# A change to a kernel

A Trainium2 kernel in Tile for eight cores. Each change is traced through the code before it is run; then its result is given, and at the end why.

## The inputs

From the reference program:

~~~python
kernel_name = 'mk_flamingo_gated_d1_seqx_r4_73050d'
~~~

The reference program's inputs, by name, type and shape, before any split over the cores:

~~~text
x: bfloat16 [8, 256, 512]
ctx_2048: bfloat16 [8, 256, 512]
g_xattn: bfloat16 [1]
g_ffn: bfloat16 [1]
L0_xattn_time_decay: bfloat16 [512]
L0_xattn_time_first: bfloat16 [512]
L0_ffn_Wg: bfloat16 [512, 4]
L0_ffn_bg: bfloat16 [4]
L0_ffn_W1: bfloat16 [4, 512, 2048]
L0_ffn_W2: bfloat16 [4, 2048, 512]
~~~

## The kernel

This version passes the check below.

~~~python
import ml_dtypes
import numpy as np
import concourse.bass as bass
from concourse import mybir
from concourse.libnrt import PhysicalAddress, get_dma_mask_from_physical, logical_to_physical_core_id
BF = mybir.dt.bfloat16
F32 = mybir.dt.float32
F16 = mybir.dt.float16
A = mybir.AluOpType
AF = mybir.ActivationFunctionType
GROUP = [list(range(8))]
EPS = 1e-5
CAP = 512
PASSES = 3
WARM0 = 14
SCALE = 1024.0
STEPS = [SCALE * 128.0 ** -(k + 1) for k in range(PASSES)]
MARK = 1024.0
CAPX = 40.0
def input_shard_spec():
    core = ("core_a", "core_b", "hbm")
    expert = ("core_a", "core_b")
    return {
        "x": (core, None, None),
        "ctx_2048": (core, None, None),
        "L0_ffn_W1": (expert, None, None),
        "L0_ffn_W2": (expert, None, None),
    }
def _consts():
    p = np.arange(128)
    f = np.zeros((128, 144), np.float32)
    f[:, 0:128] = np.eye(128)
    f[:, 128] = (p + 1) * STEPS[0]
    for q in range(4):
        f[:, 132 + q] = q * 128 + p
    f[:, 136:144] = [1 - (c % 2) * 256 for c in range(8)]
    b = np.full((128, 384), 1.0 / 512, np.float32)
    b[:, 0:128] = np.eye(128)
    b[:, 128:256] = -np.eye(128)
    h = np.zeros((128, 1536), np.float32)
    h[:, 0:128] = np.eye(128)
    h[:, 128:256] = (p[:, None] < p[None, :]).astype(np.float32) - 1.0 + MARK * np.eye(128)
    h[:, 256:384] = 1.0
    h[:, 384:640] = np.arange(1, 257) + MARK
    for k in range(PASSES):
        h[:, 640 + 128 * k : 768 + 128 * k] = STEPS[k]
        h[:, 1024 + 128 * k : 1152 + 128 * k] = (p + 1) * STEPS[k]
    s1 = np.zeros((32, 16, 128), np.float32)
    for j in range(16):
        s1[2 * j : 2 * j + 2, j] = 1.0
    s2 = np.zeros((32, 8, 2, 128), np.float32)
    for i in range(8):
        s2[i, i, 0] = 1.0
        s2[8 + i, i, 1] = 1.0
    sl = np.concatenate([s1.reshape(32, -1), s2.reshape(32, -1)], axis=1)
    return f, b.astype(ml_dtypes.bfloat16), h.astype(np.float16), sl.astype(np.float16)
def kernel(tc, ins, outs):
    nc = tc.nc
    x, ctx, out = ins["x"], ins["ctx_2048"], outs[0]
    W1, W2 = ins["L0_ffn_W1"], ins["L0_ffn_W2"]
    pid = nc.vector.partition_id()
    exp_id = nc.vector.snap(pid // 2)
    cf_np, cb_np, ch_np, sel_np = _consts()
    with tc.sbuf_pool(name="sb", bufs=1) as sb, tc.sbuf_pool(name="wk", bufs=2) as wk, tc.psum_pool(name="ps", bufs=1) as ps:
        count = [0]
        def bank(i, dt=F32, n=1):
            count[0] += 1
            return ps.tile([128, n * (512 if dt == F32 else 1024)], dt, name=f"bank{i}_{count[0]}", offset=i * 2048)
        def t(shape, dt, name):
            return sb.tile(shape, dt, name=name)
        V, S, P, T = nc.vector, nc.scalar, nc.gpsimd, nc.tensor
        S.preload_act_table_set("natural_log_exp_and_others")
        zz = t([128, 256], BF, "zz")
        V.memset(zz[:], 0.0)
        xb = t([128, 2, 512], BF, "xb")
        for a in range(2):
            nc.sync.dma_start(out=xb[:, a], in_=x[0][a * 128 : (a + 1) * 128])
        cf = t([128, 144], F32, "cf")
        nc.sync.dma_start(out=cf[:], in_=nc.inline_tensor(cf_np, name="cf_const")[:])
        cb = t([128, 384], BF, "cb")
        nc.sync.dma_start(out=cb[:], in_=nc.inline_tensor(cb_np, name="cb_const")[:])
        tdu = t([128, 2, 4], BF, "tdu")
        nc.sync.dma_start(out=tdu[:, 0], in_=ins["L0_xattn_time_decay"][:].rearrange("(p c) -> p c", c=4))
        nc.sync.dma_start(out=tdu[:, 1], in_=ins["L0_xattn_time_first"][:].rearrange("(p c) -> p c", c=4))
        wg = t([128, 4, 4], BF, "wg")
        nc.scalar.dma_start(out=wg[:], in_=ins["L0_ffn_Wg"][:].rearrange("(p c) e -> p c e", c=4))
        vb = t([128, 2, 512], BF, "vb")
        nc.scalar.dma_start(out=vb[:], in_=ctx[0].rearrange("(a p) f -> p a f", p=128))
        gb = t([128, 8], BF, "gb")
        P.dma_start(out=gb[:, 0:1], in_=ins["g_xattn"][:].partition_broadcast(128))
        P.dma_start(out=gb[:, 1:2], in_=ins["g_ffn"][:].partition_broadcast(128))
        P.dma_start(out=gb[:, 2:6], in_=ins["L0_ffn_bg"][:].partition_broadcast(128))
        ch = t([128, 1536], F16, "ch")
        nc.sync.dma_start(out=ch[:], in_=nc.inline_tensor(ch_np, name="ch_const")[:])
        sel = t([32, 4096], F16, "sel")
        nc.sync.dma_start(out=sel[:], in_=nc.inline_tensor(sel_np, name="sel_const")[:])
        w1 = t([128, 4, 2048], BF, "w1")
        w1v = W1[0].rearrange("(d p) h -> p d h", p=128)
        for h in range(2):
            nc.sync.dma_start(out=w1[:, :, h * 1024 : (h + 1) * 1024], in_=w1v[:, :, h * 1024 : (h + 1) * 1024])
        w2 = t([128, 16, 512], BF, "w2")
        w2v = W2[0].rearrange("(h p) d -> p h d", p=128)
        for h in range(2):
            nc.sync.dma_start(out=w2[:, h * 8 : (h + 1) * 8], in_=w2v[:, h * 8 : (h + 1) * 8])
        I32 = cf[:, 0:128]
        slotid = cf[:, 132:136]
        Ibf, nIbf, cb512 = cb[:, 0:128], cb[:, 128:256], cb[:, 256:384]
        Ih, Umark, ones, iota1 = ch[:, 0:128], ch[:, 128:256], ch[:, 256:384], ch[:, 384:640]
        stepm = [ch[:, 640 + 128 * k : 768 + 128 * k] for k in range(PASSES)]
        stepr = [ch[0:1, 1024 + 128 * k : 1152 + 128 * k] for k in range(PASSES)]
        sel1 = sel[:, 0:2048].rearrange("k (j m) -> k j m", j=16)
        sel2 = sel[:, 2048:4096].rearrange("k (i r m) -> k i r m", i=8, r=2)
        F = [t([128, 7, 256], BF, f"F{i}") for i in range(4)]
        epsc = t([128, 1], F32, "epsc")
        V.memset(epsc[:], EPS)
        ccap = t([128, 1], F32, "ccap")
        V.memset(ccap[:], CAPX)
        l8 = t([128, 2, 8], F32, "l8")
        V.memset(l8[:], -1e30)
        PP = t([128, 4, 257], BF, "PP")
        V.memset(PP[:, :, 0:1], -1e30)
        AA = t([128, 4, 257], F32, "AA")
        V.memset(AA[:, :, 0:1], 0.0)
        BB = t([128, 4, 257], F32, "BB")
        V.memset(BB[:, :, 0:1], 0.0)
        wg5 = t([128, 4, 5], F32, "wg5")
        V.memset(wg5[:, :, 4:5], 1.0 / 512)
        o512 = t([128, 128], F32, "o512")
        V.memset(o512[:], 1.0 / 512)
        order = {mybir.EngineType.DVE, mybir.EngineType.Activation, mybir.EngineType.PE}
        with tc.manual_schedule(engines=order):
            st1 = t([128, 2, 6], F32, "st1")
            mv1 = t([128, 2, 2], F32, "mv1")
            rs1 = t([128, 2], F32, "rs1")
            nm1 = t([128, 1], F32, "nm1")
            kf = t([128, 2, 512], F32, "kf")
            def rstd(a):
                S.activation(out=rs1[:, a : a + 1], in_=mv1[:, a, 1:2], func=AF.Ln, bias=epsc[:], scale=1.0)
                S.activation(out=rs1[:, a : a + 1], in_=rs1[:, a : a + 1], func=AF.Exp, scale=-0.5)
            for a in range(2):
                V.bn_stats(out=st1[:, a], in_=xb[:, a])
                V.bn_aggr(out=mv1[:, a], in_=st1[:, a])
                rstd(a)
            V.scalar_tensor_tensor(out=nm1[:], in0=mv1[:, 0, 0:1], scalar=-1.0, in1=rs1[:, 0:1], op0=A.mult, op1=A.mult)
            S.activation(out=kf[:, 0], in_=xb[:, 0], func=AF.Identity, scale=rs1[:, 0:1], bias=nm1[:])
            V.tensor_scalar(out=kf[:, 1], in0=xb[:, 1], scalar1=mv1[:, 1, 0:1], scalar2=rs1[:, 1:2], op0=A.subtract, op1=A.mult)
            wdec = t([128, 4], F32, "wdec")
            S.activation(out=wdec[:], in_=tdu[:, 0], func=AF.Exp)
            V.tensor_scalar(out=wdec[:], in0=wdec[:], scalar1=-1.0, scalar2=None, op0=A.mult)
            ucap = t([128, 4], F32, "ucap")
            V.tensor_scalar(out=ucap[:], in0=tdu[:, 1], scalar1=-1.0, scalar2=CAPX, op0=A.mult, op1=A.add)
            warmb = bank(7)
            def warm(n, dst):
                for _ in range(n):
                    T.matmul(dst, zz[:, 0:128], zz[:], start=True, stop=True)
            warm(WARM0, warmb[:, 0:256])
            kps = {}
            xps, vps = bank(2, BF), bank(3, BF)
            vT = t([128, 4, 256], BF, "vT")
            def tr_k(dst, c, start, stop):
                for a in range(2):
                    T.matmul(dst[:, a * 128 : (a + 1) * 128], kf[:, a, c:512:4], I32, start=start and a == 0, stop=stop and a == 1, is_transpose=True)
            for c in range(4):
                for a in range(2):
                    T.transpose(xps[:, c * 256 + a * 128 : c * 256 + a * 128 + 128], xb[:, a, c:512:4], Ibf)
            for c in range(4):
                for a in range(2):
                    T.transpose(vps[:, c * 256 + a * 128 : c * 256 + a * 128 + 128], vb[:, a, c:512:4], Ibf)
            tg = t([128, 2], F32, "tg")
            tgr = t([128, 2], F32, "tgr")
            bgf = t([128, 4], F32, "bgf")
            base = t([128, 1], F32, "base")
            sw = t([128, 4], F32, "sw")
            x2T = t([128, 4, 256], F32, "x2T")
            sq = t([128, 4, 256], F32, "sq")
            W = [dict() for _ in range(4)]
            def w_(c, nm):
                W[c][nm] = wk.tile([128, 256], F32, name=f"{nm}{c}", tag=nm)
                return W[c][nm]
            def kscan(c):
                kps[c] = bank(c % 2)
                tr_k(kps[c][:, 0:256], c, True, True)
                V.tensor_tensor_scan(out=PP[:, c, 1:257], data0=wdec[:, c : c + 1].to_broadcast([128, 256]), data1=kps[c][:, 0:256], initial=-1e30, op0=A.add, op1=A.max)
            def diffs(c):
                pprev, pcur = PP[:, c, 0:256], PP[:, c, 1:257]
                dz, zb = bank(4 + c % 2), bank(6 + c % 2)
                W[c]["dz"], W[c]["zb"] = dz, zb
                tr_k(dz[:, 0:256], c, True, False)
                tr_k(dz[:, 256:512], c, False, False)
                T.matmul(dz[:, 256:512], nIbf, pcur, start=False, stop=False)
                T.matmul(dz[:, 0:256], nIbf, pprev, start=False, stop=True)
                T.matmul(zb[:, 0:256], Ibf, pprev, start=True, stop=False)
                T.matmul(zb[:, 0:256], nIbf, pcur, start=False, stop=True)
            def copyv(c):
                S.copy(out=vT[:, c], in_=vps[:, c * 256 : (c + 1) * 256])
            def exps(c):
                dz, zb = W[c]["dz"], W[c]["zb"]
                e1, e2, ed, cl = (w_(c, n) for n in ("ea", "eb", "ed", "cl"))
                S.activation(out=e2[:], in_=dz[:, 256:512], func=AF.Exp)
                S.activation(out=e1[:], in_=zb[:, 0:256], func=AF.Exp, bias=wdec[:, c : c + 1])
                S.activation(out=cl[:], in_=dz[:, 0:256], func=AF.Relu, bias=ucap[:, c : c + 1], scale=-1.0)
                S.activation(out=ed[:], in_=cl[:], func=AF.Exp, bias=ccap[:], scale=-1.0)
            def evs(c):
                ev, num = w_(c, "ev"), w_(c, "num")
                P.tensor_tensor(out=ev[:], in0=W[c]["eb"][:], in1=vT[:, c], op=A.mult)
                P.tensor_tensor(out=num[:], in0=W[c]["ed"][:], in1=vT[:, c], op=A.mult)
            def scans(c):
                V.tensor_tensor_scan(out=BB[:, c, 1:257], data0=W[c]["ea"][:], data1=W[c]["eb"][:], initial=0.0, op0=A.mult, op1=A.add)
                V.tensor_tensor_scan(out=AA[:, c, 1:257], data0=W[c]["ea"][:], data1=W[c]["ev"][:], initial=0.0, op0=A.mult, op1=A.add)
            def dens(c, eng):
                den = w_(c, "den")
                eng.tensor_tensor(out=den[:], in0=W[c]["ed"][:], in1=BB[:, c, 0:256], op=A.add)
            def recs(c):
                ln, ri, den = w_(c, "ln"), w_(c, "ri"), W[c]["den"]
                S.activation(out=ln[:], in_=den[:], func=AF.Ln)
                S.activation(out=ri[:], in_=ln[:], func=AF.Exp, scale=-1.0)
            def fin(c):
                num = W[c]["num"]
                V.tensor_tensor(out=num[:], in0=num[:], in1=AA[:, c, 0:256], op=A.add)
                V.tensor_tensor(out=num[:], in0=num[:], in1=W[c]["ri"][:], op=A.mult)
                V.scalar_tensor_tensor(out=x2T[:, c], in0=num[:], scalar=tg[:, 0:1], in1=xps[:, c * 256 : (c + 1) * 256], op0=A.mult, op1=A.add)
            def stat(c):
                if c == 3:
                    S.activation(out=sq[:, c], in_=x2T[:, c], func=AF.Square)
                else:
                    P.tensor_tensor(out=sq[:, c], in0=x2T[:, c], in1=x2T[:, c], op=A.mult)
            def rpsx(c):
                for a in range(2):
                    T.matmul(rps[:, a * 8 : a * 8 + 5], x2T[:, c, a * 128 : (a + 1) * 128], wg5[:, c], start=(c == 0 and a == 0), stop=False)
            def rpsq(c):
                for a in range(2):
                    T.matmul(rps[:, a * 8 + 5 : a * 8 + 6], sq[:, c, a * 128 : (a + 1) * 128], o512[:, 0:1], start=False, stop=(c == 3 and a == 1))
            for c in range(4):
                copyv(c)
            statb = bank(3)
            rps = statb[:, 64:128]
            kscan(0)
            kscan(1)
            for c in range(4):
                T.matmul(statb[:, 0:4], cb512, wg[:, c], start=(c == 0), stop=(c == 3))
            diffs(0)
            exps(0)
            evs(0)
            diffs(1)
            V.tensor_copy(bgf[:], gb[:, 2:6])
            V.tensor_copy(sw[:], statb[:, 0:4])
            V.tensor_tensor(out=wg5[:, :, 0:4], in0=wg[:], in1=sw[:].unsqueeze(1).to_broadcast([128, 4, 4]), op=A.subtract)
            V.tensor_copy(base[:], cf[:, 136:144][:, bass.ds(pid, 1)])
            V.tensor_scalar(out=tg[:], in0=gb[:, 0:2], scalar1=2.0, scalar2=60.0, op0=A.mult, op1=A.min)
            V.tensor_scalar(out=tg[:], in0=tg[:], scalar1=-60.0, scalar2=None, op0=A.max)
            S.activation(out=tg[:], in_=tg[:], func=AF.Exp)
            scans(0)
            kscan(2)
            exps(1)
            evs(1)
            dens(0, P)
            recs(0)
            V.tensor_scalar(out=tg[:], in0=tg[:], scalar1=1.0, scalar2=None, op0=A.add)
            V.reciprocal(out=tgr[:], in_=tg[:])
            V.tensor_scalar(out=tg[:], in0=tgr[:], scalar1=-2.0, scalar2=1.0, op0=A.mult, op1=A.add)
            diffs(2)
            scans(1)
            kscan(3)
            fin(0)
            exps(2)
            evs(2)
            dens(1, P)
            recs(1)
            stat(0)
            scans(2)
            diffs(3)
            exps(3)
            evs(3)
            dens(2, P)
            recs(2)
            fin(1)
            stat(1)
            scans(3)
            dens(3, V)
            recs(3)
            fin(2)
            stat(2)
            fin(3)
            stat(3)
            wm = bank(6)
            xnp = [bank(0), bank(1)]
            def xtr(c):
                for a in range(2):
                    T.transpose(xnp[a][:, c:512:4], x2T[:, c, a * 128 : (a + 1) * 128], I32)
            warm(6, wm[:, 0:256])
            rpsx(0)
            xtr(0)
            rpsq(0)
            warm(11, wm[:, 0:256])
            rpsx(1)
            xtr(1)
            rpsq(1)
            warm(11, wm[:, 0:256])
            rpsx(2)
            xtr(2)
            rpsq(2)
            rpsx(3)
            rpsq(3)
            xtr(3)
            warm(30, wm[:, 0:256])
            rv = rps[:, 0:16].rearrange("p (a k) -> p a k", a=2)
            musq = t([128, 2], F32, "musq")
            S.activation(out=musq[:], in_=rv[:, :, 4], func=AF.Square)
            rs2 = t([128, 2], F32, "rs2")
            for a in range(2):
                V.tensor_scalar(out=rs2[:, a : a + 1], in0=rv[:, a, 5:6], scalar1=musq[:, a : a + 1], scalar2=0.0, op0=A.subtract, op1=A.max)
            S.activation(out=rs2[:], in_=rs2[:], func=AF.Ln, bias=epsc[:], scale=1.0)
            S.activation(out=rs2[:], in_=rs2[:], func=AF.Exp, scale=-0.5)
            for a in range(2):
                V.scalar_tensor_tensor(out=l8[:, a, 0:4], in0=rv[:, a, 0:4], scalar=rs2[:, a : a + 1], in1=bgf[:], op0=A.mult, op1=A.add)
            m8 = t([128, 2, 8], F32, "m8")
            for a in range(2):
                V.max(out=m8[:, a], in_=l8[:, a])
            D = t([128, 2, 5], F32, "D")
            V.tensor_tensor(out=D[:, :, 4:5], in0=m8[:, :, 1:2], in1=m8[:, :, 0:1], op=A.subtract)
            V.tensor_tensor(out=D[:, :, 0:4], in0=l8[:, :, 0:4], in1=m8[:, :, 0:1].to_broadcast([128, 2, 4]), op=A.subtract)
            nmu = t([128, 2], F32, "nmu")
            V.tensor_scalar(out=nmu[:], in0=rv[:, :, 4], scalar1=-1.0, scalar2=None, op0=A.mult)
            E = t([128, 2, 5], F32, "E")
            S.activation(out=E[:], in_=D[:], func=AF.Exp)
            M = t([128, 2, 4], F32, "M")
            M1 = t([128, 2, 4], F32, "M1")
            V.tensor_tensor(out=M[:], in0=l8[:, :, 0:4], in1=m8[:, :, 1:2].to_broadcast([128, 2, 4]), op=A.is_ge)
            V.tensor_scalar(out=M1[:], in0=M[:], scalar1=-1.0, scalar2=None, op0=A.add)
            dn = t([128, 2, 1], F32, "dn")
            V.tensor_scalar(out=dn[:], in0=E[:, :, 4:5], scalar1=1.0, scalar2=1.0 / SCALE, op0=A.add, op1=A.mult)
            V.tensor_tensor(out=M[:], in0=M[:], in1=E[:, :, 0:4], op=A.mult)
            V.reciprocal(out=dn[:], in_=dn[:])
            sc = t([128, 2, 4], F32, "sc")
            for a in range(2):
                V.scalar_tensor_tensor(out=sc[:, a], in0=M[:, a], scalar=dn[:, a], in1=M1[:, a], op0=A.mult, op1=A.add)
            sall = t([128, 8, 2, 4], F32, "sall")
            with tc.collective(replica_groups=GROUP, shared_outs=[sall[:]], sems=1) as cc:
                cc.remote_dma_broadcast_einops(sall[:], sc[:], remote_sem=cc.sems[0], repeat="R p a e -> S p R a e")
                cc.wait_inc(cc.sems[0], 16, acquire=[sall[:]])
            x2 = t([128, 2, 512], F32, "x2")
            xn = t([128, 2, 512], BF, "xn")
            nmr = t([128, 2], F32, "nmr")
            V.tensor_tensor(out=nmr[:], in0=nmu[:], in1=rs2[:], op=A.mult)
            for a in range(2):
                S.activation(out=xn[:, a], in_=xnp[a][:], func=AF.Identity, scale=rs2[:, a : a + 1], bias=nmr[:, a : a + 1])
            for a in range(2):
                S.copy(out=x2[:, a], in_=xnp[a][:])
            xall = t([128, 8, 2, 512], BF, "xall")
            with tc.collective(replica_groups=GROUP, shared_outs=[xall[:]], sems=1) as cc:
                cc.remote_dma_broadcast_einops(xall[:], xn[:], remote_sem=cc.sems[0], repeat="R p a f -> S p R a f")
                cc.wait_inc(cc.sems[0], 16, acquire=[xall[:]])
            so = sall[:, :, :, bass.ds(exp_id, 1)].rearrange("p r a o -> p r (a o)")
            pc = t([128, 8, 2, 2], F16, "pc")
            V.tensor_copy(pc[:, :, :, 0], so)
            V.tensor_tensor(out=pc[:, :, :, 1], in0=so, in1=pc[:, :, :, 0], op=A.subtract)
            pps = bank(2, F16)
            T.transpose(pps[0:32, 0:128], pc[:].rearrange("p r a k -> p (r a k)"), Ih)
            prow = t([32, 128], F16, "prow")
            V.tensor_copy(prow[:], pps[0:32, 0:128])
            rows = [bank(4, F32, 2), bank(6, F32, 2)]
            for j in range(16):
                T.matmul(rows[j // 8][:, (j % 8) * 128 : (j % 8) * 128 + 128], sel1[:, j], prow[:], start=True, stop=True)
            thr = cf[:, 128:129]
            tha = thr
            inds = []
            tbt = bank(3)
            wps = bank(0)
            scrD = t([128, 1024], BF, "scrD")
            scrA = t([128, 1024], BF, "scrA")
            for k in range(PASSES):
                cD = t([128, 1], F32, f"cD{k}")
                cA = t([128, 1], F32, f"cA{k}")
                V.tensor_scalar(out=scrD[:], in0=rows[0][:], scalar1=thr, scalar2=None, op0=A.is_ge, op1=A.add, accum_out=cD[:])
                S.activation(out=scrA[:], in_=rows[1][:], func=AF.Sign, bias=tha, scale=-1.0, accum_out=cA[:])
                ind = t([128, 1], F16, f"ind{k}")
                V.tensor_scalar(out=ind[:], in0=cD[:], scalar1=2.0, scalar2=cA[:], op0=A.mult, op1=A.is_ge)
                inds.append(ind)
                tb = tbt[:, k : k + 1]
                warm(10, wps[:, 0:256])
                last = k + 1 == PASSES
                if not last:
                    T.matmul(tb, stepr[k + 1], ones[0:1, 0:1], start=True, stop=False)
                for i in range(k + 1):
                    T.matmul(tb, stepm[i], inds[i][:], start=(last and i == 0), stop=(i == k))
                thr = tb
                if not last:
                    thb = t([128, 1], F32, f"thb{k}")
                    S.copy(out=thb[:], in_=tb)
                    tha = thb[:]
            S.activation(out=scrA[0:1, 0:1], in_=scrA[0:1, 0:1], func=AF.Gelu)
            mask = t([128, 16], F16, "mask")
            V.tensor_scalar(out=mask[:].rearrange("p (r a) -> p r a", a=2), in0=so, scalar1=thr, scalar2=None, op0=A.is_ge)
            warm(3, wps[:, 0:256])
            sps = bank(2)
            T.matmul(sps[:, 0:16], ones, mask[:], start=True, stop=True)
            T.matmul(sps[:, 16:32], Umark, mask[:], start=True, stop=True)
            warm(6, wps[:, 0:256])
            cum = t([128, 16], F32, "cum")
            V.tensor_tensor_scan(out=cum[:], data0=ones[:, 0:16], data1=sps[:, 0:16], initial=0.0, op0=A.mult, op1=A.add)
            val = t([128, 16], F32, "val")
            V.scalar_tensor_tensor(out=val[:], in0=cum[:], scalar=base[:], in1=sps[:, 16:32], op0=A.add, op1=A.add)
            vg = t([128, 16], F32, "vg")
            V.tensor_tensor(out=vg[:], in0=cum[:], in1=sps[:, 16:32], op=A.add)
            vall = t([128, 8, 8, 2], F32, "vall")
            with tc.collective(replica_groups=GROUP, shared_outs=[vall[:]], sems=1) as cc:
                cc.remote_dma_broadcast_einops(vall[:].rearrange("p r c a -> p r (c a)"), vg[:], remote_sem=cc.sems[0], repeat="R p f -> S p R f")
                cc.wait_inc(cc.sems[0], 16, acquire=[vall[:]])
            tps = [bank(4), bank(5)]
            ohs = []
            for j in range(16):
                oh = sb.tile([128, 256], BF, name=f"oh{j}")
                V.tensor_scalar(out=oh[:], in0=iota1, scalar1=val[:, j : j + 1], scalar2=None, op0=A.is_equal)
                ohs.append(oh)
            def disp(j):
                for dt in range(4):
                    T.matmul(tps[dt // 2][:, dt % 2 * 256 : dt % 2 * 256 + 256], xall[:, j // 2, j % 2, dt * 128 : (dt + 1) * 128], ohs[j][:], start=(j == 0 and dt % 2 == 0), stop=(j == 15 and dt % 2 == 1))
            for j in range(12):
                disp(j)
            tgs = t([128, 1], F32, "tgs")
            V.tensor_scalar(out=tgs[:], in0=tg[:, 1:2], scalar1=1.0 / SCALE, scalar2=None, op0=A.mult)
            pc2 = t([128, 2, 4, 2], F16, "pc2")
            V.tensor_scalar(out=pc2[:, 1], in0=sc[:].rearrange("p a e -> p e a"), scalar1=tgs[:], scalar2=None, op0=A.mult)
            V.tensor_scalar(out=pc2[:, 0], in0=vall[:, 0:8:2, bass.ds(pid, 1), :].rearrange("p e o a -> p e (o a)"), scalar1=-MARK, scalar2=None, op0=A.add)
            p2ps = bank(6, F16)
            T.transpose(p2ps[0:16, 0:128], pc2[:].rearrange("p k e a -> p (k e a)"), Ih)
            prow2 = t([16, 128], F16, "prow2")
            V.tensor_copy(prow2[:], p2ps[0:16, 0:128])
            for j in range(12, 16):
                disp(j)
            tok = [t([128, 2, 256], BF, f"tok{i}") for i in range(2)]
            S.copy(out=tok[0][:].rearrange("p c f -> p (c f)"), in_=tps[0][:])
            V.tensor_copy(tok[1][:].rearrange("p c f -> p (c f)"), tps[1][:])
            idr = t([128, 4, 256], F32, "idr")
            wr = t([128, 4, 256], F32, "wr")
            def crow(r, dst):
                rp = bank(0, F32, 2)
                for i in range(8):
                    T.matmul(rp[:, i * 128 : (i + 1) * 128], sel2[0:16, i, r], prow2[:], start=True, stop=True)
                V.tensor_copy(dst[:].rearrange("p e f -> p (e f)"), rp[:])
            C = []
            hT = t([128, 16, 256], BF, "hT")
            yps = {}
            def mm2(c, ht):
                for q in range(2):
                    T.matmul(yps[c][:, q * 128 : (q + 1) * 128], hT[:, ht, q * 128 : (q + 1) * 128], w2[:, ht, c * 128 : (c + 1) * 128], start=(ht == 0 and q == 0), stop=(ht == 15 and q == 1))
            for ht in range(16):
                hp = bank((2, 3, 6)[ht % 3])
                for dt in range(4):
                    T.matmul(hp[:, 0:256], w1[:, dt, ht * 128 : (ht + 1) * 128], tok[dt // 2][:, dt % 2], start=(dt == 0), stop=(dt == 3))
                S.activation(out=hT[:, ht], in_=hp[:, 0:256], func=AF.Gelu)
                if ht == 2:
                    yps[0] = bank(4)
                if ht >= 2:
                    mm2(0, ht - 2)
                if ht == 3:
                    crow(0, idr)
                if ht == 6:
                    crow(1, wr)
                    for e in range(4):
                        for q in range(4):
                            ct = sb.tile([128, 256], BF, name=f"C{e}_{q}")
                            V.scalar_tensor_tensor(out=ct[:], in0=idr[:, e], scalar=slotid[:, q : q + 1], in1=wr[:, e], op0=A.is_equal, op1=A.mult)
                            C.append(ct)
            mm2(0, 14)
            mm2(0, 15)
            Y = [t([128, 8, 2, 128], BF, f"Y{c}") for c in range(4)]
        order = order | {mybir.EngineType.Pool}
        with tc.manual_schedule(engines=order):
            with tc.collective(replica_groups=GROUP, shared_outs=[y[:] for y in Y], sems=4) as cc:
                for c in range(4):
                    if c:
                        yps[c] = bank((4, 5, 0, 1)[c])
                        for ht in range(16):
                            mm2(c, ht)
                    ysb = t([128, 2, 128], BF, f"ysb{c}")
                    S.copy(out=ysb[:].rearrange("p q f -> p (q f)"), in_=yps[c][:, 0:256])
                    cc.remote_dma_broadcast_einops(Y[c][:], ysb[:], remote_sem=cc.sems[c], repeat="R p q f -> S p R q f")
                    cc.wait_inc(cc.sems[c], 16, acquire=[Y[c][:]])
            fos = []
            ov = out.rearrange("b (a p) f -> p b a f", p=128)
            ops = [bank(b) for b in (2, 3, 6, 7)]
            with tc.collective(replica_groups=GROUP, shared_outs=[f[:] for f in F], sems=8, stream="fin") as cc:
                for h in range(2):
                    for c in (2 * h, 2 * h + 1):
                        for a in range(2):
                            o = ops[2 * h + a][:, (c % 2) * 128 : (c % 2) * 128 + 128]
                            for e in range(4):
                                for q in range(4):
                                    T.matmul(o, C[e * 4 + q][:, a * 128 : (a + 1) * 128], Y[c][:, 2 * e + q // 2, q % 2], start=(c % 2 == 0 and e == 0 and q == 0), stop=(c % 2 == 1 and e == 3 and q == 3))
                    for a in range(2):
                        i = 2 * h + a
                        fo = t([128, 256], BF, f"fo{i}")
                        fos.append(fo)
                        V.tensor_tensor(out=fo[:], in0=ops[i][:, 0:256], in1=x2[:, a, h * 256 : (h + 1) * 256], op=A.add)
                        for arm in tc.SwitchCoreId([mybir.EngineType.Pool, mybir.EngineType.SP], n=128):
                            r = arm.logical % 8
                            p0 = logical_to_physical_core_id(arm.logical - r, arm.node_id_4, trn_type="TRN2")
                            if r:
                                pa = PhysicalAddress.from_phys(p0)
                                cc.remote_dma(F[i][:, r - 1], fo[:], remote_sem=cc.sems[i], pid=pa.pnc, routing_id=pa.rid, dma_engine_mask=get_dma_mask_from_physical(arm.pa.phys, p0), local_sem=cc.sems[4 + i])
                                if i == 3:
                                    for k in range(4):
                                        cc.wait_inc(cc.sems[4 + k], bin(get_dma_mask_from_physical(arm.pa.phys, p0)).count("1"), acquire_for_writing=[fos[k][:]], block_collective=True)
                            else:
                                if i == 0:
                                    cc.wait_entry_barrier(synchronizes=[F[0][:]])
                                n = sum(bin(get_dma_mask_from_physical(logical_to_physical_core_id(arm.logical + k, arm.node_id_4, trn_type="TRN2"), p0)).count("1") for k in range(1, 8))
                                cc.wait_inc(cc.sems[i], n, acquire=[F[i][:]])
                                nc.sync.dma_start(out=ov[:, 0, a, h * 256 : (h + 1) * 256], in_=fo[:])
                                nc.sync.dma_start(out=ov[:, 1:8, a, h * 256 : (h + 1) * 256], in_=F[i][:])
~~~

## The check

Each version is built for the chip and then run in the instruction-level simulator with its race detector on. The run must end, and the outputs must be finite and agree with the reference within bounds. A version can fail by a data race, a semaphore race, a deadlock, NaN or inf, wrong values, a read of memory that it has not written, or a refusal by the build. The simulator fills memory that was never written with NaN and refuses most reads of bytes that still belong to an earlier tile. Tile gives a tile its slot at its first write; tiles of one tag take their slots in the order in which the code first writes them, while other ready work may be reordered; a deadlock over slots is found when the kernel is built. The race detector takes semaphore waits and drains, with what follows from them, as order. Queue order serves between TensorE's matmuls and transposes, except in the row-tile case below; on another engine it does not order a compute instruction's write after an earlier compute instruction's read, whatever the distance. It also counts as data races, when nothing orders them, two engines on one PSUM bank and 32-partition quadrant, reads included; two matmuls from different row tiles of one tiling mode into one bank and quadrant; and two Pool instructions in which different Q7 cores both read or both write the same 16 partitions, the cores being counted from each operand's start partition. A wait on an engine's compute instruction covers its earlier compute instructions. Most reads of SBUF or PSUM bytes last written under another tensor's name are refused, padding included.

## Change 1, to the kernel above

~~~diff
--- before.py
+++ after.py
@@ -163,9 +163,6 @@
             for c in range(4):
                 for a in range(2):
                     T.transpose(xps[:, c * 256 + a * 128 : c * 256 + a * 128 + 128], xb[:, a, c:512:4], Ibf)
-            for c in range(4):
-                for a in range(2):
-                    T.transpose(vps[:, c * 256 + a * 128 : c * 256 + a * 128 + 128], vb[:, a, c:512:4], Ibf)
             tg = t([128, 2], F32, "tg")
             tgr = t([128, 2], F32, "tgr")
             bgf = t([128, 4], F32, "bgf")
@@ -177,9 +174,10 @@
             def w_(c, nm):
                 W[c][nm] = wk.tile([128, 256], F32, name=f"{nm}{c}", tag=nm)
                 return W[c][nm]
-            def kscan(c):
+            def ktr(c):
                 kps[c] = bank(c % 2)
                 tr_k(kps[c][:, 0:256], c, True, True)
+            def pscan(c):
                 V.tensor_tensor_scan(out=PP[:, c, 1:257], data0=wdec[:, c : c + 1].to_broadcast([128, 256]), data1=kps[c][:, 0:256], initial=-1e30, op0=A.add, op1=A.max)
             def diffs(c):
                 pprev, pcur = PP[:, c, 0:256], PP[:, c, 1:257]
@@ -207,16 +205,19 @@
             def scans(c):
                 V.tensor_tensor_scan(out=BB[:, c, 1:257], data0=W[c]["ea"][:], data1=W[c]["eb"][:], initial=0.0, op0=A.mult, op1=A.add)
                 V.tensor_tensor_scan(out=AA[:, c, 1:257], data0=W[c]["ea"][:], data1=W[c]["ev"][:], initial=0.0, op0=A.mult, op1=A.add)
-            def dens(c, eng):
-                den = w_(c, "den")
-                eng.tensor_tensor(out=den[:], in0=W[c]["ed"][:], in1=BB[:, c, 0:256], op=A.add)
+            def den(c):
+                d = W[c]["zb"][:, 256:512]
+                T.matmul(d, I32, W[c]["ed"][:], start=True, stop=False)
+                T.matmul(d, I32, BB[:, c, 0:256], start=False, stop=True)
+            def nadd(c, eng):
+                num = W[c]["num"]
+                eng.tensor_tensor(out=num[:], in0=num[:], in1=AA[:, c, 0:256], op=A.add)
             def recs(c):
-                ln, ri, den = w_(c, "ln"), w_(c, "ri"), W[c]["den"]
-                S.activation(out=ln[:], in_=den[:], func=AF.Ln)
+                ln, ri = w_(c, "ln"), w_(c, "ri")
+                S.activation(out=ln[:], in_=W[c]["zb"][:, 256:512], func=AF.Ln)
                 S.activation(out=ri[:], in_=ln[:], func=AF.Exp, scale=-1.0)
             def fin(c):
                 num = W[c]["num"]
-                V.tensor_tensor(out=num[:], in0=num[:], in1=AA[:, c, 0:256], op=A.add)
                 V.tensor_tensor(out=num[:], in0=num[:], in1=W[c]["ri"][:], op=A.mult)
                 V.scalar_tensor_tensor(out=x2T[:, c], in0=num[:], scalar=tg[:, 0:1], in1=xps[:, c * 256 : (c + 1) * 256], op0=A.mult, op1=A.add)
             def stat(c):
@@ -230,72 +231,82 @@
             def rpsq(c):
                 for a in range(2):
                     T.matmul(rps[:, a * 8 + 5 : a * 8 + 6], sq[:, c, a * 128 : (a + 1) * 128], o512[:, 0:1], start=False, stop=(c == 3 and a == 1))
+            ktr(0)
+            ktr(1)
             for c in range(4):
-                copyv(c)
-            statb = bank(3)
-            rps = statb[:, 64:128]
-            kscan(0)
-            kscan(1)
-            for c in range(4):
-                T.matmul(statb[:, 0:4], cb512, wg[:, c], start=(c == 0), stop=(c == 3))
+                for a in range(2):
+                    T.transpose(vps[:, c * 256 + a * 128 : c * 256 + a * 128 + 128], vb[:, a, c:512:4], Ibf)
+            pscan(0)
+            V.tensor_scalar(out=tg[:], in0=gb[:, 0:2], scalar1=2.0, scalar2=60.0, op0=A.mult, op1=A.min)
+            pscan(1)
+            V.tensor_scalar(out=tg[:], in0=tg[:], scalar1=-60.0, scalar2=None, op0=A.max)
             diffs(0)
+            ktr(2)
+            diffs(1)
+            copyv(0)
+            copyv(1)
+            S.activation(out=tg[:], in_=tg[:], func=AF.Exp)
             exps(0)
             evs(0)
-            diffs(1)
             V.tensor_copy(bgf[:], gb[:, 2:6])
-            V.tensor_copy(sw[:], statb[:, 0:4])
-            V.tensor_tensor(out=wg5[:, :, 0:4], in0=wg[:], in1=sw[:].unsqueeze(1).to_broadcast([128, 4, 4]), op=A.subtract)
             V.tensor_copy(base[:], cf[:, 136:144][:, bass.ds(pid, 1)])
-            V.tensor_scalar(out=tg[:], in0=gb[:, 0:2], scalar1=2.0, scalar2=60.0, op0=A.mult, op1=A.min)
-            V.tensor_scalar(out=tg[:], in0=tg[:], scalar1=-60.0, scalar2=None, op0=A.max)
-            S.activation(out=tg[:], in_=tg[:], func=AF.Exp)
-            scans(0)
-            kscan(2)
-            exps(1)
-            evs(1)
-            dens(0, P)
-            recs(0)
             V.tensor_scalar(out=tg[:], in0=tg[:], scalar1=1.0, scalar2=None, op0=A.add)
             V.reciprocal(out=tgr[:], in_=tg[:])
             V.tensor_scalar(out=tg[:], in0=tgr[:], scalar1=-2.0, scalar2=1.0, op0=A.mult, op1=A.add)
+            scans(0)
+            den(0)
+            ktr(3)
+            exps(1)
+            copyv(2)
+            copyv(3)
+            nadd(0, P)
+            evs(1)
+            pscan(2)
+            statb = bank(3)
+            rps = statb[:, 64:128]
+            for c in range(4):
+                T.matmul(statb[:, 0:4], cb512, wg[:, c], start=(c == 0), stop=(c == 3))
+            V.tensor_copy(sw[:], statb[:, 0:4])
+            V.tensor_tensor(out=wg5[:, :, 0:4], in0=wg[:], in1=sw[:].unsqueeze(1).to_broadcast([128, 4, 4]), op=A.subtract)
+            recs(0)
             diffs(2)
             scans(1)
-            kscan(3)
+            den(1)
+            exps(2)
+            nadd(1, P)
+            evs(2)
+            pscan(3)
             fin(0)
-            exps(2)
-            evs(2)
-            dens(1, P)
             recs(1)
+            diffs(3)
             stat(0)
             scans(2)
-            diffs(3)
+            den(2)
             exps(3)
+            nadd(2, P)
             evs(3)
-            dens(2, P)
+            fin(1)
             recs(2)
-            fin(1)
             stat(1)
             scans(3)
-            dens(3, V)
+            wm = bank(2)
+            xnp = [bank(0), bank(1)]
+            def xtr(c):
+                for a in range(2):
+                    T.transpose(xnp[a][:, c:512:4], x2T[:, c, a * 128 : (a + 1) * 128], I32)
+            rpsx(0)
+            xtr(0)
+            rpsq(0)
+            den(3)
+            rpsx(1)
+            xtr(1)
+            rpsq(1)
             recs(3)
+            nadd(3, V)
             fin(2)
             stat(2)
             fin(3)
             stat(3)
-            wm = bank(6)
-            xnp = [bank(0), bank(1)]
-            def xtr(c):
-                for a in range(2):
-                    T.transpose(xnp[a][:, c:512:4], x2T[:, c, a * 128 : (a + 1) * 128], I32)
-            warm(6, wm[:, 0:256])
-            rpsx(0)
-            xtr(0)
-            rpsq(0)
-            warm(11, wm[:, 0:256])
-            rpsx(1)
-            xtr(1)
-            rpsq(1)
-            warm(11, wm[:, 0:256])
             rpsx(2)
             xtr(2)
             rpsq(2)
@@ -365,6 +376,7 @@
             tha = thr
             inds = []
             tbt = bank(3)
+            tba = bank(1)
             wps = bank(0)
             scrD = t([128, 1024], BF, "scrD")
             scrA = t([128, 1024], BF, "scrA")
@@ -385,8 +397,12 @@
                     T.matmul(tb, stepm[i], inds[i][:], start=(last and i == 0), stop=(i == k))
                 thr = tb
                 if not last:
+                    ta = tba[:, k : k + 1]
+                    T.matmul(ta, stepr[k + 1], ones[0:1, 0:1], start=True, stop=False)
+                    for i in range(k + 1):
+                        T.matmul(ta, stepm[i], inds[i][:], start=False, stop=(i == k))
                     thb = t([128, 1], F32, f"thb{k}")
-                    S.copy(out=thb[:], in_=tb)
+                    S.copy(out=thb[:], in_=ta)
                     tha = thb[:]
             S.activation(out=scrA[0:1, 0:1], in_=scrA[0:1, 0:1], func=AF.Gelu)
             mask = t([128, 16], F16, "mask")
@@ -482,8 +498,8 @@
             ops = [bank(b) for b in (2, 3, 6, 7)]
             with tc.collective(replica_groups=GROUP, shared_outs=[f[:] for f in F], sems=8, stream="fin") as cc:
                 for h in range(2):
-                    for c in (2 * h, 2 * h + 1):
-                        for a in range(2):
+                    for c, a in [(2 * h + k % 2, k // 2) if h else (k // 2, k % 2) for k in range(4)]:
+                        if True:
                             o = ops[2 * h + a][:, (c % 2) * 128 : (c % 2) * 128 + 128]
                             for e in range(4):
                                 for q in range(4):
~~~

### Trace

1. The hunks, in order.
- (a) The `vps` transposes (bank 3) are cut from their early place.
- (b) `kscan` splits into `ktr` (PE, banks 0/1) and `pscan` (DVE, `PP`).
- (c) `dens` becomes `den`: two fp32 matmuls into `zb[:, 256:512]` (banks 6/7). Tag `den` disappears. `nadd` takes over the `AA` addition. `recs` reads PSUM.
- (d) The pipeline is reordered; `wm` moves from bank 6 to bank 2; three `warm` bursts go; `rpsx/xtr/rpsq` for c = 0, 1 move up around `den(3)`.
- (e) `tba = bank(1)` and a second threshold chain `ta` feed `S.copy`.
- (f) The final `(c, a)` loop gets another order for h = 1.

2. Hunks (a) and (b): who writes before whom?
- PE order is `warm`, xps, `ktr(0)`, `ktr(1)`, vps, `diffs(0)`, `ktr(2)`, `diffs(1)`. `pscan(0)` reads `kps[0]` in bank 0.
- `ktr(2)` reuses bank 0 and needs only `pscan(0)`, earlier in code. `ktr(3)` reuses bank 1 after `pscan(1)`. `diffs(c)` reads `PP[:, c]`, and every `pscan(c)` precedes it: 0 and 1 before `diffs(0)`, 2 before `diffs(2)`, 3 before `diffs(3)`.
- `copyv(0..1)` follow the vps transposes and precede `evs(0)`; `copyv(2..3)` precede `evs(2)`. `statb`, the next tenant of bank 3, is first written after `copyv(3)`. No reader lacks its writer.

3. `den` operands.
- `I32` is `cf[:, 0:128]`, fp32 in SBUF; `W[c]["ed"]` and `BB` are fp32 in SBUF. The output is 256 fp32 columns, bytes 1024 to 2048 of one bank.
- The first matmul has `start=True`, the second adds: ed + BB[0:256], the old sum. Column 0 of `BB` is memset to 0.
- Can a zero of the identity meet inf? `ed` is exp(40 − relu(...)), at most about 2.4e17. `BB` is a scan of `ea` and `eb`, exponentials of differences against a running maximum, so it stays finite.

4. Does `start=True` in `den` spoil `zb[:, 0:256]`? The PSUM page of the Trainium skill says that the flag clears bits over the whole bank and leaves the data. The group in columns 0:256 has closed with `stop=True`. Its reader, `e1` in `exps(c)`, comes before `ed` on ScalarE, and `den` consumes `ed`. A wait on `ed` covers `e1`. This also keeps PE and ACT apart on the bank.

5. Is `zb` reused too early?
- zb2 takes bank 6 from zb0. The last reader is the Ln of `recs(0)`, placed before `diffs(2)`. zb3 takes bank 7 from zb1, and `recs(1)` stands before `diffs(3)`.
- `zb(1)` takes bank 7 after `warmb`, whose only accesses are PE writes. dz2 and dz3 follow `exps(0)` and `exps(1)`.

6. The `wk` tags with two slots: can they lock?
- `num`: `evs(2)` writes num2 before `fin(0)` in the code, and num2 needs num0's slot, last used by `fin(0)`. What does `fin(0)` need? `nadd(0, P)`, earlier than `evs(2)`; `recs(0)`, earlier on ACT; `tg`. On DVE it sits behind `scans(1)` and `pscan(3)`, which need `evs(1)` and `ktr(3)`. None needs num2.
- If Pool reordered num2 ahead of `nadd(0)`, the chain would close on itself; but num2 has no slot until num0 is released, and that comes after `nadd(0)`.
- num3 in `evs(3)` needs `fin(1)`. That needs `nadd(1, P)` and `recs(1)`, and on DVE stands after `scans(2)`, which needs `evs(2)`. None needs num3.
- ea2, eb2, ev2 follow `scans(0)`; ed2 follows `den(0)`; ed3 follows `den(1)`, before `exps(3)`. ri2 in `recs(2)` follows `fin(0)`; ri3 follows `fin(1)`. Each consumer comes first in the code.

7. Cycles between the ordered queues.
- `den(0)` on PE waits for `scans(0)`, which waits for `evs(0)` and the `tg` Exp. That Exp comes after `copyv(1)` on ACT. `diffs(1)` is already issued, so `exps(1)` runs.
- `statb` matmuls wait for `copyv(3)`, after `exps(1)`; `sw` waits for them; `scans(1)` comes after. `recs(0)` waits for `den(0)`, earlier on PE. `diffs(2)` waits for `recs(0)`.
- Tail: PE takes `den(2)`, `rpsx(0)`, `xtr(0)`, `rpsq(0)`, `den(3)`. `rpsq(0)` needs `stat(0)` on Pool, which needs `fin(0)`. `den(3)` needs `scans(3)`, ahead of `nadd(3, V)`. `rpsx(1)` needs `fin(1)` and `rpsq(1)` needs `stat(1)`; neither needs `recs(3)`. Every edge points backwards in the code.

8. `nadd` on Pool: `num` and `AA` are SBUF tiles on all partitions, so no PSUM operand reaches GpSimd and each core keeps its own 16 partitions. `scans(c)` precedes each `nadd(c)`, and `evs(c)` wrote `num`. The cross-engine edges are between named tiles that Tile tracks. `nadd(3, V)` follows `scans(3)` on DVE, with `evs(3)` earlier.

9. `wm = bank(2)`, while `xps` lives there until `fin(3)`. The `tile()` call comes earlier, so is `xps` overwritten? The only remaining write is `warm(30, wm[:, 0:256])`, after `xtr(3)`, and the slot is given at that first write, after the readers in `fin(3)`. Closed. `pps = bank(2, F16)` comes later still.

10. `xnp` banks 0 and 1: `xtr(0)` comes after `pscan(2)` and `pscan(3)`, the last reads of `kps[2]` and `kps[3]`. `rps` shares bank 3 with `statb[:, 0:4]`; `rpsx(0)` clears bits with `start`, and `sw` has been read by then. Later a = 1 columns find clear bits and overwrite once, then add. `den(3)` falls between these matmuls but in bank 7, and `xtr` in banks 0 and 1, so no open sum loses its bits.

11. `tg`, `bgf`, `base`, `wg5`: `tg` goes through multiply/min, max, Exp, add 1, reciprocal, affine in the old order, all before `fin(0)`. `wg5` and `bgf` are complete before `rpsx(0)` and the logits.

12. `tba` in bank 1. The previous tenant `xnp[1]` is read by the `xn` activation and the `x2` copy, both before the loop.
- k = 0: column 0 gets stepr[1] + stepm[0]·ind0. k = 1: column 1 gets stepr[2] plus two terms. k = 2 writes none, as `last` is true. `thb` therefore equals `tb`, the same operands in the same order.
- Could PE write column 1 while ACT reads column 0? Both belong to one tile, whose same-bank accesses by two engines Tile serializes. `start` at k = 1 clears bits only, and column 0 is closed.
- The K = 1 `stepr` and K = 128 `stepm` matmuls into one bank: do they form different row tiles of one mode? Both start at partition 0, so neither sits on another row position.
- Bank 1 is next taken by `crow` with `bank(0, F32, 2)`, after the last `thb` copy.

13. Final loop. h = 0: (0,0), (0,1), (1,0), (1,1), as before. h = 1: (2,0), (3,0), (2,1), (3,1). Each `ops[2 * h + a]` still sees the even c with `start` first, then the odd c with `stop`; the two a use different banks. The comprehension's `k` does not leak. `Y[3]` is acquired in the earlier collective.

14. Weighing: no fault found. The riskiest access is num2's early first write ahead of `fin(0)`; it closes because nothing that `fin(0)` needs waits for num2 (step 6). Next is `den` in the `zb` bank, closed by `recs(0)` before `diffs(2)`. The forecast is a pass.

Verdict before the run: it passes the check (chance of passing: 86 in 100).

### Result

The version passed the check.

## Why change 1 passed

A near version read memory that it had not written, or went out of bounds:

~~~text
concourse.bass_interp.WorkerFailure: Worker process crashed during simulation: 1 (exit code 1), 2 (exit code 1), 3 (exit code 1), 4 (exit code 1), 5 (exit code 1), 6 (exit code 1), 7 (exit code 1), 8 (exit code 1)
Worker 1 raised RuntimeError: Attempt to read data for sbuf tensor PP_146 (id: 25) accessed memory that's uninitialized
(The other workers' errors are in this exception's `raised`, and on stderr.)
~~~

From that version to this one:

~~~diff
--- before.py
+++ after.py
@@ -237,15 +237,11 @@
                 for a in range(2):
                     T.transpose(vps[:, c * 256 + a * 128 : c * 256 + a * 128 + 128], vb[:, a, c:512:4], Ibf)
-            diffs(0)
-            ktr(2)
-            diffs(1)
-            statb = bank(3)
-            rps = statb[:, 64:128]
-            for c in range(4):
-                T.matmul(statb[:, 0:4], cb512, wg[:, c], start=(c == 0), stop=(c == 3))
             pscan(0)
             V.tensor_scalar(out=tg[:], in0=gb[:, 0:2], scalar1=2.0, scalar2=60.0, op0=A.mult, op1=A.min)
             pscan(1)
             V.tensor_scalar(out=tg[:], in0=tg[:], scalar1=-60.0, scalar2=None, op0=A.max)
+            diffs(0)
+            ktr(2)
+            diffs(1)
             copyv(0)
             copyv(1)
@@ -267,4 +263,8 @@
             evs(1)
             pscan(2)
+            statb = bank(3)
+            rps = statb[:, 64:128]
+            for c in range(4):
+                T.matmul(statb[:, 0:4], cb512, wg[:, c], start=(c == 0), stop=(c == 3))
             V.tensor_copy(sw[:], statb[:, 0:4])
             V.tensor_tensor(out=wg5[:, :, 0:4], in0=wg[:], in1=sw[:].unsqueeze(1).to_broadcast([128, 4, 4]), op=A.subtract)
~~~

The easiest place to break was the split of `kscan` into `ktr` and `pscan`. `diffs(c)` puts `PP[:, c, 0:256]` and `PP[:, c, 1:257]` into PE matmuls, and only `pscan(c)` writes columns 1 to 256; the memset covers `PP[:, :, 0:1]` alone. Here `pscan(0)` and `pscan(1)` stand before `diffs(0)` and `diffs(1)`, `pscan(2)` before `diffs(2)` and `pscan(3)` before `diffs(3)`.

The near version had `diffs(0)`, `ktr(2)`, `diffs(1)` above `pscan(0)`. Its message names the tile: "sbuf tensor PP_146 ... uninitialized". Dependencies follow the order in which the code traces accesses, so a read traced before its write gets no edge to it, and the ordered PE queue reached `diffs(0)` with those columns unwritten; the message names no instruction, but only `diffs` reads `PP`, and `diffs(0)` is its first call on PE.

The other risks close too: `recs(0)` reads `zb` in bank 6 before `diffs(2)` refills it, `den(c)` follows `scans(c)`, and `copyv(3)` empties bank 3 before the `statb` matmuls, which the near version also placed ahead of it.

The trace in hindsight. The forecast was right. Step 2 decided it, listing each `pscan(c)` ahead of its `diffs(c)`; the near version's message confirms that check.

Step 9's "The only remaining write" is true of `wm`, whose other three bursts the change deletes. `pps`, `sps` and later tiles write bank 2 only after it, and the conclusion stands.

Step 6 rightly allows for Pool reordering, as Pool is not among the engines in the first `order`; the slot rule it states closes that case. Step 7's "Every edge points backwards in the code" holds for the edges it lists, not for the slot waits of num2 and num3, which point forward to `fin(0)` and `fin(1)`, as step 6 shows. The pass settles the doubts over slot cycles, the K = 1 and K = 128 matmuls in `tba`, and the `num` slots for the simulator and build; nothing was run on a chip.

To carry over. When a helper that wrote and then fed a tile is split and its calls reordered, check for every index that the writing call still stands in the code before each reader, counting what an initial memset really covers.
